# A change to a kernel

A Trainium2 kernel in raw Bass. Each change is traced through the code before it is run; then its result is given, and at the end why.

## The inputs

From the reference program:

~~~python
kernel_name = 'mk_vit_tower_postln_d1_tok_img256_r4_991035'
~~~

The reference program's inputs, by name, type and shape:

~~~text
x: float32 [16, 3, 128, 128]
L0_tok_conv_w: float32 [64, 3, 16, 16]
L0_tok_conv_b: float32 [64]
L0_tok_ln_w: float32 [64]
L0_tok_ln_b: float32 [64]
L0_tok_qkv_w: float32 [192, 64]
L0_tok_qkv_b: float32 [192]
L0_tok_proj_w: float32 [64, 64]
L0_tok_proj_b: float32 [64]
L0_tok_ff_w1: float32 [256, 64]
L0_tok_ff_b1: float32 [256]
L0_tok_ff_w2: float32 [64, 256]
L0_tok_ff_b2: float32 [64]
L0_attn_Wq: float32 [64, 64]
L0_attn_bq: float32 [64]
L0_attn_Wk: float32 [64, 64]
L0_attn_bk: float32 [64]
L0_attn_Wv: float32 [64, 64]
L0_attn_bv: float32 [64]
L0_attn_beta: float32 [2]
L0_ffn_ln1_w: float32 [64]
L0_ffn_ln2_w: float32 [64]
L0_ffn_wq: float32 [64, 64]
L0_ffn_wk: float32 [32, 64]
L0_ffn_wv: float32 [32, 64]
L0_ffn_wo: float32 [64, 64]
L0_ffn_router_w: float32 [8, 64]
L0_ffn_w1: float32 [8, 170, 64]
L0_ffn_w2: float32 [8, 64, 170]
L0_ffn_w3: float32 [8, 170, 64]
~~~

## The kernel

This version passes the check below. Parts that the changes do not touch are left out, as marked.

~~~python
from contextlib import ExitStack
import concourse.bass as bass
from concourse import mybir
ALU = mybir.AluOpType
ACT = mybir.ActivationFunctionType
AX = mybir.AxisListType.X
F32 = mybir.dt.float32
F32R = mybir.dt.float32r
BF16 = mybir.dt.bfloat16
P = 128
B, C, IMG, PATCH = 16, 3, 128, 16
GRID = IMG // PATCH
N = GRID * GRID
D = 64
HALF = 64
COLS = B * N * D // P
HC = COLS // 2
KCH = C * PATCH * PATCH // P
W8 = B // 2
HEADS, HD = 8, 8
FF = 256
FH, FHD, FKV = 4, 16, 2
NE, HID = 8, 170
CH = -(-NE * HID // P)
UPBUF = 3
def experts_of(chunk):
    return range(chunk * P // HID, min((chunk * P + P - 1) // HID, NE - 1) + 1)
DOWN_AT = [D * sum(len(experts_of(ch)) for ch in range(n)) for n in range(CH + 1)]
EPS = 1e-5
EPS_RMS = 1e-6
PACK_A = dict(ident=P, conv=KCH * D, conv_b=D, ones=P, pos=N, ln_w=1, ln_b=1)
PACK_B = dict(ff1=FF, ff1_b=2, ff2=2 * D, ff2_b=1, wq=P, wk=P, wv=P, proj=P, bq=1, bk=1, bv=1, bp=1,
              head_mask=HEADS // 2)
PACK_C = dict(aq=P, ak=P, av=P, abq=1, abk=1, abv=D, beta=2, cosines=2 * N,
              fq=P, fq_turned=P, fk=P, fk_turned=P, fv=2 * FKV * FHD, fo=P, router=NE, rope_cos=N, rope_sin=N,
              causal=2 * N, fhead_mask=FH // 2, rank=NE, ln1=1, ln2=1, centring=P)
PACK_D = dict(up=2 * CH * P)
PACK_E = dict(down=DOWN_AT[CH])
def width(pack):
    return sum(pack.values())
def columns(pack, name):
    at = 0
    for key, n in pack.items():
        if key == name:
            return slice(at, at + n)
        at += n
    raise KeyError(name)
def build(nc, x, pack_a, pack_b, pack_c, pack_d, pack_e, out):
    with ExitStack() as ctx:
        def sb(name, shape, dt=F32):
            return ctx.enter_context(nc.sbuf_tensor(name, shape, dt))
        made = {}
        def sem(name):
            if name not in made:
                made[name] = ctx.enter_context(nc.semaphore(name))
            return made[name]
        idle_bf = sb("idle_bf", [P, 512], BF16)
        PS = ctx.enter_context(nc.psum_tensor("PS", [P, 8, 512], F32))
        A = sb("pack_a_sb", [P, width(PACK_A)])
# ... lines 60 to 65 left out
        def a(name):
            return A[:, columns(PACK_A, name)]
        def b(name):
            return Bp[:, columns(PACK_B, name)]
        def c(name):
            return Cp[:, columns(PACK_C, name)]
# ... lines 72 to 76 left out
        patches = shared_p[:, :].rearrange("q (k c) -> q k c", k=2)
        x_patches = shared_f[:, :].rearrange("q (k c) -> q k c", k=2)
        means = sb("means", [P, DOWN_AT[CH] // D])
        squares = sb("squares", [P, COLS])
        normed = sb("normed", [P, COLS])
        sq_sums = sb("sq_sums", [P, 8])
        var = sb("var", [P, 8])
        rstd = sb("rstd", [P, 8])
        var_rms = sb("var_rms", [P, 8])
        rstd_rms = sb("rstd_rms", [P, 8])
        spare = sb("spare", [P, 1])
        minus_half = sb("minus_half", [P, 8])
        pos_b = sb("pos_b", [P, N])
        proj_bias = sb("proj_bias", [P, 1])
        h0 = sb("h0", [P, COLS])
        hidden = shared_f[:, :].rearrange("q (m s c) -> q m s c", m=2, s=2)
        f1 = sb("f1", [P, COLS])
        h2 = sb("h2", [P, COLS])
        h3 = sb("h3", [P, COLS])
        qf = sb("qf", [P, COLS])
        kf = sb("kf", [P, COLS])
        k_heads = shared_h[:, 0:W8 * 4 * N].rearrange("q (w h n) -> q w h n", w=W8, h=4)
        vo = sb("vo", [P, 2, W8, 4, 2, HD + 1])
        r1 = sb("r1", [P, W8, HEADS])
        top = sb("top", [P, 2, HEADS])
        shifted = sb("shifted", [P, 2, COLS])
# ... lines 103 to 106 left out
        k2 = sb("k2", [P, COLS])
        v2 = sb("v2", [P, W8, D + 1])
        s2 = sb("s2", [P, COLS])
        on = s2[:, :].rearrange("q (w d) -> q w d", d=D)
        s2_top = sb("s2_top", [P, W8])
        s2_shift = sb("s2_shift", [P, COLS])
        p2 = sb("p2", [P, 4, P])
        r2 = sb("r2", [P, W8])
        o2 = attended
        sum2 = h2
        h4 = sb("h4", [P, COLS])
        h4n = kf
        h4f = h0
        rope = shared_f[:, :].rearrange("q (k c) -> q k c", k=4)
        kr = sb("kr", [P, COLS])
        q3 = qf
        vo3 = sb("vo3", [P, 2, W8, FKV, 2, FHD + 1])
        k3_heads = shared_x[:, 0:W8 * 2 * N].rearrange("q (w h n) -> q w h n", w=W8, h=2)
        causal_bf = sb("causal_bf", [P, 2 * N], BF16)
        ident_bf = sb("ident_bf", [P, P], BF16)
        attended3 = attended
        h5 = f1
        h45 = attended
        h5n = normed
        parts = sb("parts", [P, W8, 2, N])
        xf = sb("xf", [P, 2, COLS], F32R)
        router_s = sb("router_s", [P, NE])
        router_hi = sb("router_hi", [P, NE], F32R)
        router_lo = sb("router_lo", [P, NE], F32R)
        gate = shared_f[:, 0:UPBUF * COLS].rearrange("q (k c) -> q k c", k=UPBUF)
        hh = shared_h[:, 0:CH * 2 * COLS].rearrange("q (c s t) -> q c s t", c=CH, s=2)
# ... lines 138 to 146 left out
        def tiles(t):
            return t[:, :].rearrange("q (t d) -> q t d", d=D)
        def half(t, g):
            return t[:, g * HC:(g + 1) * HC]
        def vo_part(h2, p, g):
            return vo[HALF * h2:HALF * h2 + HALF, p, 4 * g:4 * g + 4, :, h2, 0:HD]
        def vo3_part(h2, p, g):
            return vo3[HALF * h2:HALF * h2 + HALF, p, 4 * g:4 * g + 4, :, h2, 0:FHD]
        SCORE_BANKS1 = (6, 2)
        UP_BANKS = (3, 6, 0)
        DOWN_BANKS = (5, 2, 3, 4)
        block = ctx.enter_context(nc.Block())
        @block.sync
        def _(sp):
            def load_x(k):
                ch, ph = k // 2, k % 2
                rows = x[:, ch].rearrange("b (i r) w -> b i (r w)", i=GRID)[:, :, ph * 1024:(ph + 1) * 1024]
                sp.dma_start(x_sb[:, k, :], rows).then_inc(sem(f"x_loaded{k}"), 16)
            sp.dma_start(A[:, :], pack_a).then_inc(sem("pack_a_loaded"), 16)
            for k in range(KCH):
# ... lines 167 to 177 left out
        def _(pe):
            mm, tp = nc.tensor.matmul, nc.tensor.transpose
            ident = a("ident")
            def stay_awake(n, bank):
                for _ in range(n):
                    mm(PS[:, bank, :], idle_bf[:, 0:P], idle_bf[:, :], start=True, stop=True)
            def conv_transposes(k):
                pe.wait_ge(sem("x_grouped"), k + 1)
                if k >= 2:
                    pe.wait_ge(sem("patches_copied_act"), k - 1)
                    pe.wait_ge(sem("patches_copied_dve"), k - 1)
                for j in range(GRID):
                    t = tp(PS[:, 2 * (k % 2) + j // 4, (j % 4) * P:(j % 4 + 1) * P], x_patches[:, k % 2, j * P:(j + 1) * P], ident)
                    if j % 4 == 3:
                        t.then_inc(sem("patches_turned"), 1)
            def conv_products(k):
                pe.wait_ge(sem("patches_copied_act"), k + 1)
                pe.wait_ge(sem("patches_copied_dve"), k + 1)
                w = a("conv")[:, k * D:(k + 1) * D]
                if k == 0:
                    pe.wait_ge(sem("conv_centred"), 1)
                    mm(PS[:, 4, :].rearrange("q (j d) -> q j d", d=D), a("ones")[0:1, :],
                       a("conv_b")[0:1].unsqueeze(1).to_broadcast([1, GRID, D]), start=True, stop=False, skip_group_check=True)
                for j in range(GRID):
                    m = mm(PS[:, 4, j * D:(j + 1) * D], patches[:, k % 2, j * P:(j + 1) * P], w,
                           start=False, stop=(k == KCH - 1), skip_group_check=True)
                m.then_inc(sem("conv_summed"), 1)
            def ffn(name, src, u_banks):
                for g in range(2):
                    pe.wait_ge(sem(name + "_in"), g + 1)
                    for m in range(2):
                        for s in range(2):
                            r = slice(HALF * s, HALF * s + HALF)
                            t = mm(PS[:, u_banks[g] + s, m * HC:(m + 1) * HC], b("ff1")[r, m * P:(m + 1) * P],
                                   src[r, g * HC:(g + 1) * HC], start=True, stop=True)
                    t.then_inc(sem(name + "_up"), 1)
                for g in range(2):
                    pe.wait_ge(sem(name + "_gelu"), 2 * g + 2)
                    for s in range(2):
                        r = slice(HALF * s, HALF * s + HALF)
                        for m in range(2):
                            t = mm(PS[r, 6 + g, 0:HC], b("ff2")[:, m * D:(m + 1) * D],
                                   hidden[:, m, s, g * HC:(g + 1) * HC], start=(m == 0), stop=(m == 1))
                    t.then_inc(sem(name + "_down"), 1)
            def values(src, w, wide, bank, g):
                for u in (2 * g, 2 * g + 1):
                    at = (u % 2) * 2 * wide
                    t = mm(PS[:, bank, at:at + 2 * wide], src[:, u * P:(u + 1) * P], w, start=True, stop=True)
                return t
            pe.wait_ge(sem("idle_made"), 1)
            stay_awake(10, 7)
            pe.wait_ge(sem("pack_a_loaded"), 16)
            for k in range(KCH):
# ... lines 231 to 233 left out
            conv_products(KCH - 1)
            stay_awake(12, 7)
            for g in range(2):
                pe.wait_ge(sem("ln0_normed"), g + 1)
                for j in range(4 * g, 4 * g + 4):
                    for s in range(2):
                        r = slice(HALF * s, HALF * s + HALF)
                        t = mm(PS[r, 5, j * D:(j + 1) * D], normed[r, j * D:(j + 1) * D], ident[r, r],
                               start=True, stop=True)
            t.then_inc(sem("emb_turned"), 1)
            pe.wait_ge(sem("pack_b_loaded"), 16)
            mm(PS[:, 4, 0:1], b("proj"), b("bv"), start=True, stop=True).then_inc(sem("proj_bv"), 1)
            stay_awake(3, 7)
            ffn("ffn1", h0, (0, 2))
            for g in range(2):
                pe.wait_ge(sem("f1_ready"), g + 1)
                cols = slice(g * HC, (g + 1) * HC)
                mm(PS[:, 2 * g, 0:HC], b("wq"), f1[:, cols], start=True, stop=True).then_inc(sem("q1_mm"), 1)
                mm(PS[:, 2 * g + 1, 0:HC], b("wk"), f1[:, cols], start=True, stop=True).then_inc(sem("k1_mm"), 1)
                if g == 0:
                    pe.wait_ge(sem("proj_bias_made"), 1)
                values(f1, b("wv"), D, 4 + g, g).then_inc(sem("v1_mm"), 1)
            def scores1(w):
                if w % 4 == 0:
                    pe.wait_ge(sem("q1_act"), w // 4 + 1)
                    pe.wait_ge(sem("k1_act"), w // 4 + 1)
                    pe.wait_ge(sem("k1_dve"), w // 4 + 1)
                if w == 1:
                    pe.wait_ge(sem("q1_act"), 2)
                    pe.wait_ge(sem("kf_ready"), 2)
                if w >= 2:
                    pe.wait_ge(sem("att1_shifted"), w - 1)
                stay_awake(1, SCORE_BANKS1[w % 2])
                for s in range(2):
                    for hg in range(2):
                        rows = slice(HALF * s + 32 * hg, HALF * s + 32 * hg + 32)
                        t = mm(PS[HALF * s:HALF * s + HALF, SCORE_BANKS1[w % 2] + hg, 0:HC], qf[rows, w * N:(w + 1) * N],
                               k_heads[rows, w].rearrange("q h n -> q (h n)"), start=True, stop=True)
                t.then_inc(sem("att1_scores"), 1)
            def turn1(w):
                pe.wait_ge(sem("att1_shifted"), w + 1)
                if w >= 2:
                    pe.wait_ge(sem("att1_probs"), w - 1)
                for ch in range(4):
                    t = tp(PS[:, w % 2, ch * P:(ch + 1) * P], shifted[:, w % 2, ch * P:(ch + 1) * P], ident)
                t.then_inc(sem("att1_turned"), 1)
            def mix1(w):
                if w % 4 == 0:
                    pe.wait_ge(sem("v1_act"), w // 4 + 1)
                    pe.wait_ge(sem("v1_dve"), w // 4 + 1)
                pe.wait_ge(sem("att1_probs"), w + 1)
                wide = 2 * (HD + 1)
                for s in range(2):
                    r = slice(HALF * s, HALF * s + HALF)
                    for ch in range(4):
                        at = ((w % 4) * 4 + ch) * wide
                        t = mm(PS[r, 4 + w // 4, at:at + wide], probs[:, w % 2, ch * P + s * HALF:ch * P + (s + 1) * HALF],
                               vo[:, w % 2, (w // 2) * 2 + s, ch].rearrange("q e d -> q (e d)"), start=True, stop=True)
                t.then_inc(sem("att1_mixed"), 1)
            pe.wait_ge(sem("vo_made"), 1)
            for w in range(W8 + 2):
                if w < W8:
                    scores1(w)
                if 1 <= w <= W8:
                    turn1(w - 1)
                if w >= W8:
                    stay_awake(2, 6)
                if w >= 2:
                    mix1(w - 2)
            def mixed_to_features(name, bank, g):
                pe.wait_ge(sem(name + "_divided"), g + 1)
                for w in range(4 * g, 4 * g + 4):
                    for s in range(2):
                        r = slice(HALF * s, HALF * s + HALF)
                        t = mm(PS[r, bank, (w % 4) * N:(w % 4 + 1) * N], on[r, w, :], ident[r, r], start=True, stop=True)
                t.then_inc(sem(name + "_back"), 1)
            def project1(g):
                pe.wait_ge(sem("att1_ready"), g + 1)
                mm(PS[:, 2 + g, 0:HC], b("proj"), half(attended, g),
                   start=True, stop=True).then_inc(sem("proj_mm"), 1)
            for g in range(2):
                stay_awake(1 + g, 6)
                mixed_to_features("att1", g, g)
            for g in range(2):
                stay_awake(1, 6)
                project1(g)
            stay_awake(1, 6)
            ffn("ffn2", h2, (0, 4))
            pe.wait_ge(sem("pack_c_loaded"), 16)
            for g in range(2):
                pe.wait_ge(sem("h3_ready"), g + 1)
                cols = slice(g * HC, (g + 1) * HC)
                mm(PS[:, 4 * g, 0:HC], c("aq"), h3[:, cols], start=True, stop=True).then_inc(sem("q2_mm"), 1)
                mm(PS[:, 4 * g + 1, 0:HC], c("ak"), h3[:, cols], start=True, stop=True).then_inc(sem("k2_mm"), 1)
                pe.wait_ge(sem("v2_centred"), 2)
                values(h3, c("av"), D, 4 * g + 2, g).then_inc(sem("v2_mm"), 1)
                for u in (2 * g, 2 * g + 1):
                    t = mm(PS[:, 4 * g + 3, (u % 2) * P:(u % 2 + 1) * P], h3[:, u * P:(u + 1) * P], c("centring"),
                           start=True, stop=True)
                t.then_inc(sem("h3_turned"), 1)
            for g in range(2):
                pe.wait_ge(sem("q2_act"), g + 1)
                pe.wait_ge(sem("k2_dve"), g + 1)
                for w in range(4 * g, 4 * g + 4):
                    for s in range(2):
                        r = slice(HALF * s, HALF * s + HALF)
                        t = mm(PS[r, 4 * g, (w % 4) * N:(w % 4 + 1) * N], q2[r, w * N:(w + 1) * N],
                               k2[r, w * N:(w + 1) * N], start=True, stop=True)
                t.then_inc(sem("att2_scores"), 1)
            stay_awake(6, 1)
            for g in range(2):
                pe.wait_ge(sem("att2_shifted"), g + 1)
# ... lines 346 to 348 left out
            for g in range(2):
                pe.wait_ge(sem("v2_ready"), g + 1)
                pe.wait_ge(sem("att2_probs"), g + 1)
                for u in (2 * g, 2 * g + 1):
                    for s in range(2):
                        for p in range(2):
                            r = slice(HALF * p, HALF * p + HALF)
                            at = ((u % 2) * 2 + s) * (D + 1)
                            t = mm(PS[r, 4 * g + 2, at:at + D + 1], p2[r, u, s * HALF:(s + 1) * HALF],
                                   v2[r, 2 * u + s, :], start=True, stop=True)
                t.then_inc(sem("att2_mixed"), 1)
            stay_awake(17, 1)
            for g in range(2):
                pe.wait_ge(sem("h4n_ready"), g + 1)
# ... lines 363 to 365 left out
            for g in range(2):
                pe.wait_ge(sem("h4f_ready"), g + 1)
                cols = slice(g * HC, (g + 1) * HC)
                for n, name in enumerate(("fq", "fq_turned", "fk", "fk_turned")):
                    t = mm(PS[:, 1 + 4 * g + n // 2, (n % 2) * HC:(n % 2 + 1) * HC], c(name), h4f[:, cols],
                           start=True, stop=True)
                    if n % 2:
                        t.then_inc(sem("qk3_mm"), 1)
                values(h4f, c("fv"), FKV * FHD, 3 + 4 * g, g).then_inc(sem("v3_mm"), 1)
            def scores3(g):
                stay_awake(2, 4 * g)
                pe.wait_ge(sem("q3_ready"), g + 1)
                pe.wait_ge(sem("k3_ready"), g + 1)
                for w in range(4 * g, 4 * g + 4):
                    for s in range(2):
                        r = slice(HALF * s, HALF * s + HALF)
                        for hg in range(2):
                            rows = slice(HALF * s + 32 * hg, HALF * s + 32 * hg + 32)
                            at = PS[r, 4 * g + hg, (w % 4) * P:(w % 4 + 1) * P]
                            mm(at, ident_bf[:, r], causal_bf[:, :], start=True, stop=False)
                            t = mm(at, q3[rows, w * N:(w + 1) * N], k3_heads[rows, w].rearrange("q h n -> q (h n)"),
                                   start=False, stop=True)
                t.then_inc(sem("att3_scores"), 1)
            def turn3(i):
                if i >= 2:
                    pe.wait_ge(sem("att3_probs"), i - 1)
                    stay_awake(1, 2 + 4 * (i % 2))
                pe.wait_ge(sem("att3_shifted"), i + 1)
                for n in range(4):
                    t = tp(PS[:, 2 + 4 * (i % 2), n * P:(n + 1) * P], shifted[:, i % 2, n * P:(n + 1) * P], ident)
                t.then_inc(sem("att3_turned"), 1)
            def mix3(i):
                g, ch = i // 2, i % 2
                if ch == 0:
                    pe.wait_ge(sem("v3_ready"), g + 1)
                pe.wait_ge(sem("att3_probs"), i + 1)
                wide = 2 * (FHD + 1)
                for w in range(4 * g, 4 * g + 4):
                    for s in range(2):
                        r = slice(HALF * s, HALF * s + HALF)
                        at = ((w % 4) * FKV + ch) * wide
                        t = mm(PS[r, 3 + 4 * g, at:at + wide],
                               probs[:, i % 2, (w % 4) * P + s * HALF:(w % 4) * P + (s + 1) * HALF],
                               vo3[:, w % 2, (w // 2) * 2 + s, ch].rearrange("q e d -> q (e d)"), start=True, stop=True)
                t.then_inc(sem("att3_mixed"), 1)
            pe.wait_ge(sem("causal_made"), 1)
            pe.wait_ge(sem("ident_bf_made"), 1)
            for g in range(2):
# ... lines 414 to 419 left out
            for g in range(2):
                stay_awake(1, 0)
                mixed_to_features("att3", 2 + 4 * g, g)
            for g in range(2):
                pe.wait_ge(sem("att3_ready"), g + 1)
# ... lines 425 to 442 left out
            for s in range(2):
                for ch in range(CH):
# ... lines 445 to 447 left out
                    for v in range(2):
                        at = (2 * ch + v) * P
                        mm(PS[:, UP_BANKS[n % UPBUF] + v, :], up_hi[:, at:at + P], xf[:, s, :], start=True, stop=False)
                        t = mm(PS[:, UP_BANKS[n % UPBUF] + v, :], up_lo[:, at:at + P], xf[:, s, :], start=False, stop=True)
                        t.then_inc(sem("up_mm"), 1)
            pe.wait_ge(sem("down_centred"), 1)
            for n in range(8):
# ... lines 455 to 465 left out
                for ch in range(CH):
                    ex = experts_of(ch)
                    t = mm(PS[:, bank, ex[0] * D:(ex[-1] + 1) * D], hh[:, ch, s, tok],
                           down_w[:, DOWN_AT[ch]:DOWN_AT[ch + 1]],
                           start=(ch == 0), stop=(ch == CH - 1), skip_group_check=True)
                t.then_inc(sem("down_mm"), 1)
        @block.scalar
        def _(act):
            f = nc.scalar.activation
            for k in range(KCH):
                act.wait_ge(sem("patches_turned"), 2 * k + 1)
                if k >= 2:
                    act.wait_ge(sem("conv_summed"), k - 1)
                f(patches[:, k % 2, 0:512], PS[:, 2 * (k % 2), :], ACT.Copy).then_inc(sem("patches_copied_act"), 1)
            def squares_of(name, ready, count, src):
                for g in range(2):
                    act.wait_ge(sem(ready), count[g])
                    f(half(squares, g), half(src, g), ACT.Square).then_inc(sem(name + "_squared"), 1)
            def gelus(name, u_banks):
                for g in range(2):
                    act.wait_ge(sem(name + "_up"), g + 1)
                    for m in range(2):
                        f(hidden[:, m, :, g * HC:(g + 1) * HC],
                          PS[:, u_banks[g]:u_banks[g] + 2, m * HC:(m + 1) * HC],
                          ACT.Gelu_apprx_tanh, bias=b("ff1_b")[:, m:m + 1]).then_inc(sem(name + "_gelu"), 1)
            squares_of("ln0", "conv_summed", (KCH, KCH), PS[:, 4, :])
            act.wait_ge(sem("pack_b_loaded"), 16)
            gelus("ffn1", (0, 2))
            for g in range(2):
                act.wait_ge(sem("ffn1_down"), g + 1)
                f(half(f1, g), PS[:, 6 + g, 0:HC], ACT.Identity, bias=b("ff2_b")).then_inc(sem("f1_ready"), 1)
            for g in range(2):
                ws = slice(4 * g, 4 * g + 4)
                cols = slice(g * HC, (g + 1) * HC)
                act.wait_ge(sem("q1_mm"), g + 1)
                f(half(qf, g), PS[:, 2 * g, 0:HC], ACT.Identity, bias=b("bq")).then_inc(sem("q1_act"), 1)
                act.wait_ge(sem("kf_ready"), g + 1)
                for h in (2, 3):
                    t = f(k_heads[:, ws, h, :], half(kf, g).rearrange("q (w n) -> q w n", n=N), ACT.Copy,
                          scale=b("head_mask")[:, h:h + 1])
                t.then_inc(sem("k1_act"), 1)
                if g == 0:
                    act.wait_ge(sem("vo_made"), 1)
                act.wait_ge(sem("v1_mm"), g + 1)
                src = PS[HALF:P, 4 + g, 0:HC].rearrange("q (t c e d) -> q t c e d", t=4, c=4, e=2)
                for h2_ in range(2):
                    t = f(vo_part(h2_, 1, g), src[:, :, :, h2_, :], ACT.Copy)
                t.then_inc(sem("v1_act"), 1)
            scale1 = float(HD) ** -0.5
            for w in range(W8):
                act.wait_ge(sem("att1_turned"), w + 1)
                if w >= 2:
                    act.wait_ge(sem("att1_mixed"), w - 1)
                f(probs[:, w % 2, :], PS[:, w % 2, :], ACT.Exp, scale=scale1).then_inc(sem("att1_probs"), 1)
            for g in range(2):
                act.wait_ge(sem("att1_back"), g + 1)
                f(half(attended, g), PS[:, g, 0:HC], ACT.Copy).then_inc(sem("att1_ready"), 1)
            gelus("ffn2", (0, 4))
            act.wait_ge(sem("pack_c_loaded"), 16)
            for g in range(2):
                ws = slice(4 * g, 4 * g + 4)
                cols = slice(g * HC, (g + 1) * HC)
                act.wait_ge(sem("q2_mm"), g + 1)
                f(half(q2, g), PS[:, 4 * g, 0:HC], ACT.Identity, bias=c("abq")).then_inc(sem("q2_act"), 1)
            for g in range(2):
                act.wait_ge(sem("att2_turned"), g + 1)
                f(p2[:, 2 * g:2 * g + 2, :], PS[:, 4 * g + 1, 0:HC].rearrange("q (u n) -> q u n", n=P),
                  ACT.Exp).then_inc(sem("att2_probs"), 1)
            squares_of("ln1", "ln1_in", (1, 2), sum2)
            for g in range(2):
                act.wait_ge(sem("h4_turned"), g + 1)
                f(half(h4f, g), PS[:, 4 * g, 0:HC], ACT.Copy, scale=c("ln1")).then_inc(sem("h4f_ready"), 1)
            for g in range(2):
                act.wait_ge(sem("v3_mm"), g + 1)
                if g == 0:
                    act.wait_ge(sem("vo3_made"), 1)
                for h2_ in range(2):
                    for p in range(2):
                        src = PS[HALF * p:HALF * (p + 1), 3 + 4 * g, 0:P].rearrange(
                            "q (t c d) -> q t c d", t=4, c=FKV)
                        t = f(vo3_part(h2_, p, g), src, ACT.Copy)
                t.then_inc(sem("v3_ready"), 1)
                act.wait_ge(sem("kr_ready"), g + 1)
                for h in range(2):
                    t = f(k3_heads[:, 4 * g:4 * g + 4, h, :], half(kr, g).rearrange("q (w n) -> q w n", n=N),
                          ACT.Copy, scale=c("fhead_mask")[:, h:h + 1])
                t.then_inc(sem("k3_ready"), 1)
            scale3 = float(FHD) ** -0.5
            for i in range(4):
                act.wait_ge(sem("att3_turned"), i + 1)
                if i >= 2:
                    act.wait_ge(sem("att3_mixed"), i - 1)
                f(probs[:, i % 2, :], PS[:, 2 + 4 * (i % 2), :], ACT.Exp, scale=scale3).then_inc(sem("att3_probs"), 1)
            for g in range(2):
                act.wait_ge(sem("att3_back"), g + 1)
                f(half(attended3, g), PS[:, 2 + 4 * g, 0:HC], ACT.Copy).then_inc(sem("att3_ready"), 1)
            squares_of("rms2", "h5_ready", (1, 2), h5)
            act.wait_ge(sem("parts_turned"), 1)
            f(xf[:, 0, :], PS[:, 1, :], ACT.Copy).then_inc(sem("xf_ready"), 1)
            act.wait_ge(sem("logits_read"), 1)
            f(small["exp"][:, :, :], small["shift"][:, :, :], ACT.Exp).then_inc(sem("router_exp"), 1)
            for n in range(2 * CH):
                act.wait_ge(sem("up_mm"), 2 * n + 1)
                if n >= UPBUF:
                    act.wait_ge(sem("hh_ready"), n - UPBUF + 1)
                f(gate[:, n % UPBUF, :], PS[:, UP_BANKS[n % UPBUF], :], ACT.Silu).then_inc(sem("gated"), 1)
            for s in range(2):
                act.wait_ge(sem("h6_ready"), s + 1)
                f(half(squares, s).rearrange("q (u d) -> q u d", d=D), h6[:, :, s, :], ACT.Square).then_inc(sem("lnf_squared"), 1)
        @block.gpsimd
        def _(pool):
            g_ = nc.gpsimd
            g_.memset(idle_bf[:, :], 0.0).then_inc(sem("idle_made"), 1)
            g_.memset(minus_half[:, :], -0.5).then_inc(sem("minus_half_made"), 1)
            g_.memset(v2[:, :, D:D + 1], 1.0).then_inc(sem("v2_ones"), 1)
            g_.memset(vo[:, :, :, :, :, :], 0.0).then_inc(sem("vo_zero"), 1)
            for h2_ in range(2):
                pool.wait_ge(sem("vo_zero"), h2_ + 1)
                g_.memset(vo[HALF * h2_:HALF * h2_ + HALF, :, :, :, h2_, HD:HD + 1], 1.0).then_inc(sem("vo_zero"), 1)
            pool.wait_ge(sem("vo_zero"), 3)
            g_.memset(spare[:, 0:1], 0.0).then_inc(sem("vo_made"), 1)
            def powers(name, dst=rstd, src=var):
                for g in range(2):
                    pool.wait_ge(sem(name + "_var"), g + 1)
                    g_.tensor_tensor(dst[:, 4 * g:4 * g + 4], src[:, 4 * g:4 * g + 4],
                                     minus_half[:, 4 * g:4 * g + 4], ALU.pow).then_inc(sem(name + "_rstd"), 1)
            pool.wait_ge(sem("minus_half_made"), 1)
            powers("ln0")
            g_.memset(vo3[:, :, :, :, :, :], 0.0).then_inc(sem("vo3_zero"), 1)
            for h2_ in range(2):
                pool.wait_ge(sem("vo3_zero"), h2_ + 1)
                g_.memset(vo3[HALF * h2_:HALF * h2_ + HALF, :, :, :, h2_, FHD:FHD + 1], 1.0).then_inc(sem("vo3_zero"), 1)
            pool.wait_ge(sem("vo3_zero"), 3)
            g_.memset(spare[:, 0:1], 0.0).then_inc(sem("vo3_made"), 1)
            pool.wait_ge(sem("pack_c_loaded"), 16)
            g_.tensor_scalar(router_s[:, :], c("router"), c("ln2"), None, ALU.mult).then_inc(sem("router_s"), 1)
            pool.wait_ge(sem("router_s"), 1)
            g_.tensor_copy(router_hi[:, :], router_s[:, :]).then_inc(sem("router_h"), 1)
            pool.wait_ge(sem("router_h"), 1)
            g_.tensor_tensor(router_lo[:, :], router_s[:, :], router_hi[:, :].bitcast(F32),
                             ALU.subtract).then_inc(sem("router_made"), 1)
            g_.tensor_copy(causal_bf[:, :], c("causal")).then_inc(sem("causal_made"), 1)
            g_.tensor_copy(ident_bf[:, :], a("ident")).then_inc(sem("ident_bf_made"), 1)
            pool.wait_ge(sem("up_w_loaded"), 16)
            g_.tensor_scalar(up_w[:, :], up_w[:, :], c("ln2"), None, ALU.mult).then_inc(sem("up_scaled"), 1)
            pool.wait_ge(sem("up_scaled"), 1)
            g_.tensor_copy(up_hi[:, :], up_w[:, :]).then_inc(sem("up_h"), 1)
            pool.wait_ge(sem("up_h"), 1)
            g_.tensor_tensor(up_lo[:, :], up_w[:, :], up_hi[:, :].bitcast(F32), ALU.subtract).then_inc(sem("up_split"), 1)
            powers("rms1", rstd_rms, var_rms)
            powers("ln1")
            for g in range(2):
                pool.wait_ge(sem("rope_q"), g + 1)
                g_.tensor_tensor(half(q3, g), half(rope[:, 0], g), half(rope[:, 1], g), ALU.add).then_inc(sem("q3_ready"), 1)
            powers("rms2")
            pool.wait_ge(sem("h5_ready"), 2)
            g_.tensor_tensor(h45[:, :], h4[:, :], h5[:, :], ALU.add).then_inc(sem("h45_ready"), 1)
            powers("lnf")
        @block.vector
        def _(ve):
            v = nc.vector
            def centre(name, w, n):
                blocks = w.rearrange("q (n d) -> q n d", d=D)
                v.reduce_sum(means[:, 0:n], blocks, AX).then_inc(sem(name + "_sum"), 1)
                ve.wait_ge(sem(name + "_sum"), 1)
                return v.scalar_tensor_tensor(out=blocks, in0=means[:, 0:n].unsqueeze(2).to_broadcast([P, n, D]),
                                              scalar=-1.0 / D, in1=blocks, op0=ALU.mult, op1=ALU.add)
            def sum_squares(name, g):
                ve.wait_ge(sem(name + "_squared"), g + 1)
                v.reduce_sum(sq_sums[:, 4 * g:4 * g + 4], tiles(squares)[:, 4 * g:4 * g + 4], AX)\
                    .then_inc(sem(name + "_sq_sum"), 1)
            def variance(name, g, dst, factor, eps):
                ts = slice(4 * g, 4 * g + 4)
                v.tensor_scalar(dst[:, ts], sq_sums[:, ts], factor, eps, ALU.mult, ALU.add).then_inc(sem(name + "_var"), 1)
            def scale(name, g, dst, src, by):
                ts = slice(4 * g, 4 * g + 4)
                ve.wait_ge(sem(name + "_rstd"), g + 1)
                return v.tensor_tensor(tiles(dst)[:, ts], tiles(src)[:, ts], by[:, ts].unsqueeze(2).to_broadcast([P, 4, D]),
                                       ALU.mult)
            def normalise(name, src, dst, eps):
                for g in range(2):
                    sum_squares(name, g)
                for g in range(2):
                    ve.wait_ge(sem(name + "_sq_sum"), g + 1)
                    variance(name, g, var, 1.0 / D, eps)
                for g in range(2):
                    scale(name, g, dst, src, rstd).then_inc(sem(name + "_normed"), 1)
            def group(k):
                ve.wait_ge(sem(f"x_loaded{k}"), 16)
                if k >= 2:
                    ve.wait_ge(sem("patches_turned"), 2 * k - 2)
                v.tensor_copy(x_patches[:, k % 2, :].rearrange("q (j r w) -> q j r w", j=GRID, r=8),
                              x_sb[:, k, :].rearrange("q (r j w) -> q j r w", r=8, j=GRID)).then_inc(sem("x_grouped"), 1)
# ... lines 659 to 678 left out
                                       op0=ALU.mult, op1=ALU.add).then_inc(sem("ffn1_in"), 1)
# ... lines 680 to 694 left out
            for g in range(2):
# ... lines 696 to 700 left out
                for h in (0, 1):
                    t = v.tensor_scalar(k_heads[:, ws, h, :], half(kf, g).rearrange("q (w n) -> q w n", n=N),
                                        b("head_mask")[:, h:h + 1], None, ALU.mult)
                t.then_inc(sem("k1_dve"), 1)
                if g == 0:
                    ve.wait_ge(sem("vo_made"), 1)
                ve.wait_ge(sem("v1_mm"), g + 1)
                src = PS[0:HALF, 4 + g, 0:HC].rearrange("q (t c e d) -> q t c e d", t=4, c=4, e=2)
                for h2_ in range(2):
                    t = v.tensor_copy(vo_part(h2_, 0, g), src[:, :, :, h2_, :])
                t.then_inc(sem("v1_dve"), 1)
            def shift(name, rows, n):
                ve.wait_ge(sem(name + "_scores"), n + 1 if name == "att1" else n // 2 + 1)
                if n >= 2:
                    ve.wait_ge(sem(name + "_turned"), n - 1)
                tops = top[:, n % 2, :].rearrange("q (b h) -> q b h", b=2)
                v.reduce_max(tops, rows, AX).then_inc(sem(name + "_top"), 1)
                ve.wait_ge(sem(name + "_top"), n + 1)
                v.tensor_tensor(shifted[:, n % 2, :].rearrange("q (b h n) -> q b h n", b=2, n=N), rows,
                                tops.unsqueeze(3).to_broadcast([P, 2, 4, N]), ALU.subtract)\
                    .then_inc(sem(name + "_shifted"), 1)
            def divide(name, bank, g, heads, size):
                ve.wait_ge(sem(name + "_mixed"), (4 if name == "att1" else 2) * (g + 1))
                mix = PS[:, bank, 0:4 * heads * (size + 1)].rearrange("q (w h d) -> q w h d", w=4, h=heads)
                rec = r1[:, 4 * g:4 * g + 4, 0:heads]
                v.reciprocal(rec, mix[:, :, :, size]).then_inc(sem(name + "_recip"), 1)
                ve.wait_ge(sem(name + "_recip"), g + 1)
                v.tensor_tensor(on[:, 4 * g:4 * g + 4, :].rearrange("q w (h d) -> q w h d", h=heads), mix[:, :, :, 0:size],
                                rec.unsqueeze(3).to_broadcast([P, 4, heads, size]), ALU.mult)\
                    .then_inc(sem(name + "_divided"), 1)
            for w in range(W8):
                banks = SCORE_BANKS1[w % 2]
                shift("att1", PS[:, banks:banks + 2, 0:HC].rearrange("q b (h n) -> q b h n", n=N), w)
                if w == 6:
                    divide("att1", 4, 0, HEADS, HD)
            divide("att1", 5, 1, HEADS, HD)
            ve.wait_ge(sem("proj_bias_made"), 1)
            for g in range(2):
                ve.wait_ge(sem("proj_mm"), g + 1)
                v.scalar_tensor_tensor(out=half(h2, g), in0=PS[:, 2 + g, 0:HC], scalar=proj_bias[:, 0:1],
                                       in1=half(h0, g), op0=ALU.add, op1=ALU.add).then_inc(sem("ffn2_in"), 1)
            for g in range(2):
                ve.wait_ge(sem("ffn2_down"), g + 1)
                v.scalar_tensor_tensor(out=half(h3, g), in0=PS[:, 6 + g, 0:HC], scalar=b("ff2_b"),
                                       in1=half(h2, g), op0=ALU.add, op1=ALU.add).then_inc(sem("h3_ready"), 1)
            for g in range(2):
                cols = slice(g * HC, (g + 1) * HC)
# ... lines 748 to 750 left out
                v.tensor_tensor(v2[:, 4 * g:4 * g + 4, 0:D], PS[:, 4 * g + 2, 0:HC].rearrange("q (t d) -> q t d", d=D),
                                c("abv").unsqueeze(1).to_broadcast([P, 4, D]), ALU.add).then_inc(sem("v2_ready"), 1)
            ve.wait_ge(sem("bias_made"), 1)
            for g in range(2):
# ... lines 755 to 828 left out
            def spread(name):
                return few[name][:, :].unsqueeze(2).to_broadcast([P, 8, NE])
# ... lines 831 to 836 left out
            v.tensor_tensor(small["shift"][:, :, :], logits, spread("top"), ALU.subtract).then_inc(sem("logits_read"), 1)
            def top_of(dst, src):
                return lambda: v.reduce_max(few[dst][:, :], small[src][:, :, :], AX)
            def pair(dst, x0, x1, op):
                return lambda: v.tensor_tensor(small[dst][:, :, :], small[x0][:, :, :], x1, op)
            def few_pair(dst, x0, x1, op):
                return lambda: v.tensor_tensor(few[dst][:, :], few[x0][:, :], few[x1][:, :], op)
# ... lines 844 to 905 left out
def layouts(np, t):
    def w(name):
        return np.asarray(t[name])
    def both(m):
        return np.concatenate([m, m], axis=0)
    def diag(m):
        n = m.shape[1]
        z = np.zeros((P, 2 * n), np.float32)
        z[:D, :n] = m
        z[D:, n:] = m
        return z
    def col(vec):
        return both(vec.reshape(D, 1))
    def row(vec):
        return np.broadcast_to(vec.reshape(1, -1), (P, vec.size))
    def pack(names, parts):
        assert {k: v.shape[1] for k, v in parts.items()} == names, \
            {k: v.shape for k, v in parts.items() if v.shape[1] != names.get(k)}
        return np.ascontiguousarray(np.concatenate([parts[k] for k in names], axis=1))
# ... lines 925 to 936 left out
        ff1=both(w("L0_tok_ff_w1").T), ff1_b=w("L0_tok_ff_b1").reshape(2, P).T,
# ... lines 938 to 953 left out
    causal = np.where(n[:, None] >= n[None, :], 0.0, -1e30).astype(np.float32)
    pack_c = pack(PACK_C, dict(
# ... lines 956 to 961 left out
        rope_cos=both(np.tile(cos, (FH, 1))), rope_sin=both(np.tile(sign * sin, (FH, 1))),
        causal=both(np.tile(causal, (1, 2))),
# ... lines 964 to 978 left out
def kernel(**inputs):
# ... lines 980 to 984 left out
    for name, arr in layouts(np, inputs).items():
        arrays[name + "_dram"] = arr
        args.append(nc.dram_tensor(name + "_dram", arr.shape, mybir.dt.from_np(arr.dtype), kind="ExternalInput").ap())
    args.append(nc.dram_tensor("out_dram", (B, N, D), F32, kind="ExternalOutput").ap())
# ... lines 989 to 992 left out
~~~

## The check

Each version is built for the chip and then run in the instruction-level simulator with its race detector on. The run must end, and the outputs must be finite and agree with the reference within bounds. A version can fail by a data race, a semaphore race, a deadlock, NaN or inf, wrong values, a read of memory that it has not written, or a refusal by the build. The simulator fills memory that was never written with NaN and refuses most reads of bytes that still belong to an earlier tile.

## Change 1, to the kernel above

~~~diff
--- before.py
+++ after.py
@@ -86,6 +86,7 @@
         rstd_rms = sb("rstd_rms", [P, 8])
         spare = sb("spare", [P, 1])
         minus_half = sb("minus_half", [P, 8])
+        table_use = sb("table_use", [P, 1])
         pos_b = sb("pos_b", [P, N])
         proj_bias = sb("proj_bias", [P, 1])
         h0 = sb("h0", [P, COLS])
@@ -122,7 +123,7 @@
         q3 = qf
         vo3 = sb("vo3", [P, 2, W8, FKV, 2, FHD + 1])
         k3_heads = shared_x[:, 0:W8 * 2 * N].rearrange("q (w h n) -> q w h n", w=W8, h=2)
-        causal_bf = sb("causal_bf", [P, 2 * N], BF16)
+        causal_bf = sb("causal_bf", [P, 8 * N], BF16)
         ident_bf = sb("ident_bf", [P, P], BF16)
         attended3 = attended
         h5 = f1
@@ -202,15 +203,15 @@
                     m = mm(PS[:, 4, j * D:(j + 1) * D], patches[:, k % 2, j * P:(j + 1) * P], w,
                            start=False, stop=(k == KCH - 1), skip_group_check=True)
                 m.then_inc(sem("conv_summed"), 1)
-            def ffn(name, src, u_banks):
-                for g in range(2):
-                    pe.wait_ge(sem(name + "_in"), g + 1)
-                    for m in range(2):
-                        for s in range(2):
-                            r = slice(HALF * s, HALF * s + HALF)
-                            t = mm(PS[:, u_banks[g] + s, m * HC:(m + 1) * HC], b("ff1")[r, m * P:(m + 1) * P],
-                                   src[r, g * HC:(g + 1) * HC], start=True, stop=True)
+            def ffn_up(name, src, u_banks, g):
+                pe.wait_ge(sem(name + "_in"), g + 1)
+                for m in range(2):
+                    for s in range(2):
+                        r = slice(HALF * s, HALF * s + HALF)
+                        t = mm(PS[:, u_banks[g] + m, s * HC:(s + 1) * HC], b("ff1")[r, m * P:(m + 1) * P],
+                               src[r, g * HC:(g + 1) * HC], start=True, stop=True)
                     t.then_inc(sem(name + "_up"), 1)
+            def ffn_down(name):
                 for g in range(2):
                     pe.wait_ge(sem(name + "_gelu"), 2 * g + 2)
                     for s in range(2):
@@ -244,7 +245,9 @@
             pe.wait_ge(sem("pack_b_loaded"), 16)
             mm(PS[:, 4, 0:1], b("proj"), b("bv"), start=True, stop=True).then_inc(sem("proj_bv"), 1)
             stay_awake(3, 7)
-            ffn("ffn1", h0, (0, 2))
+            for g in range(2):
+                ffn_up("ffn1", h0, (0, 2), g)
+            ffn_down("ffn1")
             for g in range(2):
                 pe.wait_ge(sem("f1_ready"), g + 1)
                 cols = slice(g * HC, (g + 1) * HC)
@@ -290,16 +293,6 @@
                         t = mm(PS[r, 4 + w // 4, at:at + wide], probs[:, w % 2, ch * P + s * HALF:ch * P + (s + 1) * HALF],
                                vo[:, w % 2, (w // 2) * 2 + s, ch].rearrange("q e d -> q (e d)"), start=True, stop=True)
                 t.then_inc(sem("att1_mixed"), 1)
-            pe.wait_ge(sem("vo_made"), 1)
-            for w in range(W8 + 2):
-                if w < W8:
-                    scores1(w)
-                if 1 <= w <= W8:
-                    turn1(w - 1)
-                if w >= W8:
-                    stay_awake(2, 6)
-                if w >= 2:
-                    mix1(w - 2)
             def mixed_to_features(name, bank, g):
                 pe.wait_ge(sem(name + "_divided"), g + 1)
                 for w in range(4 * g, 4 * g + 4):
@@ -311,14 +304,25 @@
                 pe.wait_ge(sem("att1_ready"), g + 1)
                 mm(PS[:, 2 + g, 0:HC], b("proj"), half(attended, g),
                    start=True, stop=True).then_inc(sem("proj_mm"), 1)
-            for g in range(2):
-                stay_awake(1 + g, 6)
-                mixed_to_features("att1", g, g)
-            for g in range(2):
-                stay_awake(1, 6)
-                project1(g)
-            stay_awake(1, 6)
-            ffn("ffn2", h2, (0, 4))
+            pe.wait_ge(sem("vo_made"), 1)
+            for w in range(W8):
+                scores1(w)
+                if w >= 1:
+                    turn1(w - 1)
+                if w >= 2:
+                    mix1(w - 2)
+            turn1(W8 - 1)
+            mix1(W8 - 2)
+            mixed_to_features("att1", 0, 0)
+            mix1(W8 - 1)
+            project1(0)
+            stay_awake(2, 7)
+            mixed_to_features("att1", 1, 1)
+            ffn_up("ffn2", h2, (4, 0), 0)
+            project1(1)
+            stay_awake(1, 7)
+            ffn_up("ffn2", h2, (4, 0), 1)
+            ffn_down("ffn2")
             pe.wait_ge(sem("pack_c_loaded"), 16)
             for g in range(2):
                 pe.wait_ge(sem("h3_ready"), g + 1)
@@ -376,16 +380,15 @@
                 stay_awake(2, 4 * g)
                 pe.wait_ge(sem("q3_ready"), g + 1)
                 pe.wait_ge(sem("k3_ready"), g + 1)
-                for w in range(4 * g, 4 * g + 4):
-                    for s in range(2):
-                        r = slice(HALF * s, HALF * s + HALF)
-                        for hg in range(2):
+                for hg in range(2):
+                    mm(PS[:, 4 * g + hg, :], ident_bf[:, :], causal_bf[:, :], start=True, stop=True, skip_group_check=True)
+                    for w in range(4 * g, 4 * g + 4):
+                        for s in range(2):
                             rows = slice(HALF * s + 32 * hg, HALF * s + 32 * hg + 32)
-                            at = PS[r, 4 * g + hg, (w % 4) * P:(w % 4 + 1) * P]
-                            mm(at, ident_bf[:, r], causal_bf[:, :], start=True, stop=False)
-                            t = mm(at, q3[rows, w * N:(w + 1) * N], k3_heads[rows, w].rearrange("q h n -> q (h n)"),
-                                   start=False, stop=True)
-                t.then_inc(sem("att3_scores"), 1)
+                            t = mm(PS[HALF * s:HALF * s + HALF, 4 * g + hg, (w % 4) * P:(w % 4 + 1) * P],
+                                   q3[rows, w * N:(w + 1) * N], k3_heads[rows, w].rearrange("q h n -> q (h n)"),
+                                   start=False, stop=True, skip_group_check=True)
+                    t.then_inc(sem("att3_scores"), 1)
             def turn3(i):
                 if i >= 2:
                     pe.wait_ge(sem("att3_probs"), i - 1)
@@ -483,12 +486,14 @@
                     f(half(squares, g), half(src, g), ACT.Square).then_inc(sem(name + "_squared"), 1)
             def gelus(name, u_banks):
                 for g in range(2):
-                    act.wait_ge(sem(name + "_up"), g + 1)
                     for m in range(2):
+                        act.wait_ge(sem(name + "_up"), 2 * g + m + 1)
                         f(hidden[:, m, :, g * HC:(g + 1) * HC],
-                          PS[:, u_banks[g]:u_banks[g] + 2, m * HC:(m + 1) * HC],
+                          PS[:, u_banks[g] + m, :].rearrange("q (s c) -> q s c", s=2),
                           ACT.Gelu_apprx_tanh, bias=b("ff1_b")[:, m:m + 1]).then_inc(sem(name + "_gelu"), 1)
             squares_of("ln0", "conv_summed", (KCH, KCH), PS[:, 4, :])
+            act.wait_ge(sem("minus_half_made"), 1)
+            f(table_use[:, :], minus_half[:, 0:1], ACT.Gelu_apprx_tanh)
             act.wait_ge(sem("pack_b_loaded"), 16)
             gelus("ffn1", (0, 2))
             for g in range(2):
@@ -520,7 +525,7 @@
             for g in range(2):
                 act.wait_ge(sem("att1_back"), g + 1)
                 f(half(attended, g), PS[:, g, 0:HC], ACT.Copy).then_inc(sem("att1_ready"), 1)
-            gelus("ffn2", (0, 4))
+            gelus("ffn2", (4, 0))
             act.wait_ge(sem("pack_c_loaded"), 16)
             for g in range(2):
                 ws = slice(4 * g, 4 * g + 4)
@@ -604,7 +609,8 @@
             pool.wait_ge(sem("router_h"), 1)
             g_.tensor_tensor(router_lo[:, :], router_s[:, :], router_hi[:, :].bitcast(F32),
                              ALU.subtract).then_inc(sem("router_made"), 1)
-            g_.tensor_copy(causal_bf[:, :], c("causal")).then_inc(sem("causal_made"), 1)
+            g_.tensor_copy(causal_bf[:, :].rearrange("q (t n) -> q t n", t=4),
+                           c("causal").unsqueeze(1).to_broadcast([P, 4, 2 * N])).then_inc(sem("causal_made"), 1)
             g_.tensor_copy(ident_bf[:, :], a("ident")).then_inc(sem("ident_bf_made"), 1)
             pool.wait_ge(sem("up_w_loaded"), 16)
             g_.tensor_scalar(up_w[:, :], up_w[:, :], c("ln2"), None, ALU.mult).then_inc(sem("up_scaled"), 1)
@@ -710,7 +716,7 @@
                     t = v.tensor_copy(vo_part(h2_, 0, g), src[:, :, :, h2_, :])
                 t.then_inc(sem("v1_dve"), 1)
             def shift(name, rows, n):
-                ve.wait_ge(sem(name + "_scores"), n + 1 if name == "att1" else n // 2 + 1)
+                ve.wait_ge(sem(name + "_scores"), n + 1)
                 if n >= 2:
                     ve.wait_ge(sem(name + "_turned"), n - 1)
                 tops = top[:, n % 2, :].rearrange("q (b h) -> q b h", b=2)
~~~

### Trace

**Step 1. The hunks.**
- New SBUF tensor `table_use` [P, 1] F32.
- `causal_bf` goes from 2*N = 128 to 8*N = 512 BF16 columns.
- `ffn` splits into `ffn_up`/`ffn_down`. The bank is now `u_banks[g] + m`, the column half is `s`, and `_up` rises once per m.
- ffn1 is called in the same order on banks (0, 2).
- The attention 1 tail is reordered; ffn2 moves to banks (4, 0); filler matmuls go to bank 7.
- `scores3`: one 512-column mask matmul per bank, then eight accumulating products; `att3_scores` rises per `hg`.
- `gelus` waits per m and reads one bank; an extra Gelu goes into `table_use`.
- Pool fills four copies of the causal mask.
- `shift` waits `n + 1` for both names.

**Step 2. FFN layout and counts.** COLS = 16*64*64/128 = 512 and HC = 256. For g=0, m=0 the PE writes bank u+0, columns 0:256 (s=0) and 256:512 (s=1), then `_up` = 1. With m=1 bank u+1 fills and `_up` = 2. For g=1 the counts are 3 and 4. ScalarE waits `2 * g + m + 1`, giving 1, 2, 3, 4. It reads `PS[:, u_banks[g] + m, :]` as [P, 2, 256] into `hidden[:, m, :, g*HC:...]`, also [P, 2, 256], with s in the same place. Could the PE write a bank being read? While bank u+0 is read the PE writes bank u+1 or the other pair. The down matmuls still wait for 2 and 4 gelus, and there are two per g. Counts and layout agree.

**Step 3. The extra Gelu.** Who wrote `minus_half`? Pool's memset, which increments `minus_half_made`, and ScalarE waits for 1 first. The only increment is that one, and Pool's own wait on it is unaffected. `table_use` is written once in full and never read. Operands are SBUF, legal for ScalarE. SBUF growth is 768 + 4 bytes per partition, small.

**Step 4. Attention 1 loop end.** At w=7 the PE issues scores1(7), turn1(6), mix1(5); then turn1(7), mix1(6), `mixed_to_features("att1", 0, 0)`, mix1(7). Does the early feature turn hit bank 0 while Exp(6) reads it? mix1(6) waits `att1_probs` >= 7, and Exp(6) was the last reader of bank 0. Exp(7) reads bank 1. Is `on[:, 0:4]` written? `att1_divided` >= 1 comes from the divide after shift(6). That divide needs `att1_mixed` >= 4, met by mix1(3), issued at w=5. No cycle: shift(7) follows it on VectorE and turn1(7) waits for shift(7), whose scores are already issued.

**Step 5. Projection and banks 1 to 3.** project1(0) waits `att1_ready` >= 1. ScalarE sets it after Exp(7), which needs `att1_turned` 8 and `att1_mixed` 6, both issued. It writes bank 2, last read by shift(7), and turn1(7) waited `att1_shifted` >= 8. The filler in bank 7 follows shift(6), the last reader there, by the same wait. mixed_to_features g=1 writes bank 1; mix1(7) waited `att1_probs` >= 8, closing Exp(7)'s read. project1(1) writes bank 3 after shift(7) while VectorE may still read bank 2; the banks differ.

**Step 6. ffn2 on banks 4, 5, then 0, 1.** For g=0 bank 4 was read by divide 0 and bank 5 by divide 1. Is divide 1 finished? mixed_to_features g=1 waits `att1_divided` >= 2, and it precedes this `ffn_up` on the PE. For g=1, banks 0 and 1 are read by the two `attended` copies. project1(1) waits `att1_ready` >= 2, so both have finished. `gelus("ffn2", (4, 0))` matches these banks.

**Step 7. Can the interleaved waits deadlock?** `ffn_up` g=0 needs `ffn2_in` >= 1. VectorE reaches that line after divide 1, which needs `att1_mixed` = 8, and then needs `proj_mm` = 1; both are issued before. `ffn2_in` = 2 needs project1(1), which precedes `ffn_up` g=1. h2 columns 0:256 are read while columns 256:512 are written, so those are disjoint. The gelus write `hidden` only after both `attended` copies in ScalarE order, as before.

**Step 8. After ffn2.** The q2 and k2 matmuls with g=0 write banks 0 and 1, which now hold the g=1 up products. Could gelu g=1 still read them? `ffn_down` waits `ffn2_gelu` >= 4 at g=1 and is earlier on the PE. For g=1, banks 4 and 5 were read by the g=0 gelus, covered by the same wait. Down products in 6 and 7 are read before `h3_ready` 2.

**Step 9. Mask operand.** The copy takes [P, 128] broadcast to [P, 4, 128] into [P, 4, 128], SBUF to SBUF on Pool, legal. `causal_made` and `ident_bf_made` are waited before scores3. The identity product gives row q of `causal_bf` on partition q. Formerly `ident_bf[:, r]` gave the same rows for each half, and every 128-column block now repeats the mask. The output is 512 fp32, exactly one bank.

**Step 10. Accumulation.** Does a start=False product add or overwrite? The mask matmul clears the bank and sets every column in all four quadrants. The Trainium skill's page "PSUM — Partial Sum Buffer" says a matmul without `first_mm` adds where the bit is set, and that `last_mm` has no effect. The products cover disjoint 128-column blocks on 64 partitions, each once, and none starts again. Row tiles: within bank 4g+hg, s=0 uses rows 32*hg into partitions 0:64, and s=1 uses rows 64+32*hg into 64:128. Each quadrant therefore sees one partial row tile after the full-array mask. The full-to-partial change also occurred before, and the TensorE page states that matmuls start and end in program order. No collision is shown.

**Step 11. The finer `att3_scores`.** Counts are 2g+hg+1, so 1 to 4; shift waits n+1. Does n read only bank 4g+ch? The call is left out. The layout is fixed by mix3: `probs` block w%4 for all four windows of g with KV group ch = i%2. scores3 puts rows 32*hg, hence heads 2hg and 2hg+1, for four windows in bank 4g+hg. One 512-column shift is therefore bank 4g+ch, complete at n+1. While VectorE reads bank 4g, the PE fills 4g+1. For g=1 the `q3_ready` and `k3_ready` waits stay ahead of the mask matmuls and products in banks 4 and 5.

**Step 12. Weighing.** No fault follows from the printed lines. The riskiest new access is `ffn_up` g=0 writing bank 5, which divide 1 reads; `pe.wait_ge(sem(name + "_divided"), g + 1)` with g=1 closes it. The leftover risk is the unprinted att3 shift call or an unprinted wait on a changed count. The forecast is a pass.

Verdict before the run: it passes the check (chance of passing: 88 in 100).

### Result

The version failed with a data race.

~~~text
PsumBankConflict: PSUM bank conflict (core 0): PE WRITE(PS) and the earlier PE WRITE(PS) both use PSUM bank 0, partitions 0-31, and nothing orders them: the earlier instruction is PE instruction #140 and engine PE is only synchronized with PE instructions through #135. PSUM collision: two Tensor Engine matmuls from different row tiles (stationary operands at SBUF partitions 0 and 64, tiling mode 64x128) write the same PSUM bank quadrant (partitions 0-127 and 0-127) without ordering. The PE array runs different row tiles of one tiling mode concurrently; on trn2 this is NRT error 1004 (PSUM_COLLISION) at 4 or more fp32 columns per matmul and silently wrong sums at 1-2 columns.
Prior Instruction I-242 :  PE Matmult wait:S[ffn1_in]>=1 out=[dt.float32@PS_set:[[4096, 128], [1, 256]]] in=[dt.float32@h0_set:[[512, 64], [1, 256]], dt.float32@pack_b_sb_set:[[907, 64], [1, 128]]] start_tensor_calc=True stop_tensor_calc=True tile_size=(64, 128) tile_position=(0, 0) 
Current Instruction I-243 :  PE Matmult out=[dt.float32@PS_set+256:[[4096, 128], [1, 256]]] in=[dt.float32@h0_set+32768:[[512, 64], [1, 256]], dt.float32@pack_b_sb_set+58048:[[907, 64], [1, 128]]] start_tensor_calc=True stop_tensor_calc=True tile_size=(64, 128) tile_position=(64, 0)  update:S[ffn1_up]++1
~~~

## Trying a fix

The message names I-242 and I-243, the first two matmuls of `ffn_up("ffn1", ...)` with g=0 and m=0. I-242 has s=0, tile position (0, 0), columns 0:256 of bank 0; I-243 has s=1, tile position (64, 0), columns 256:512. Both write all 128 partitions. The change from `u_banks[g] + s` to `u_banks[g] + m` put two row tiles in one bank; queue order does not keep them apart. Step 2 weighed only PE against ScalarE. The repair needs a completion wait between the tiles. Restoring the old banks would let gelu m=0 read banks that m=1 still writes. A new semaphore per call exhausts the supply, so `_up` carries the extra count, three per g, and `gelus` follows. The same function mends `ffn2`.

~~~diff
--- before.py
+++ after.py
@@ -206,10 +206,15 @@
             def ffn_up(name, src, u_banks, g):
                 pe.wait_ge(sem(name + "_in"), g + 1)
-                for m in range(2):
-                    for s in range(2):
-                        r = slice(HALF * s, HALF * s + HALF)
+                for s in range(2):
+                    r = slice(HALF * s, HALF * s + HALF)
+                    if s == 1:
+                        pe.wait_ge(sem(name + "_up"), 3 * g + 1)
+                    for m in range(2):
                         t = mm(PS[:, u_banks[g] + m, s * HC:(s + 1) * HC], b("ff1")[r, m * P:(m + 1) * P],
                                src[r, g * HC:(g + 1) * HC], start=True, stop=True)
-                    t.then_inc(sem(name + "_up"), 1)
+                        if s == 1:
+                            t.then_inc(sem(name + "_up"), 1)
+                    if s == 0:
+                        t.then_inc(sem(name + "_up"), 1)
             def ffn_down(name):
                 for g in range(2):
@@ -488,5 +493,5 @@
                 for g in range(2):
                     for m in range(2):
-                        act.wait_ge(sem(name + "_up"), 2 * g + m + 1)
+                        act.wait_ge(sem(name + "_up"), 3 * g + m + 2)
                         f(hidden[:, m, :, g * HC:(g + 1) * HC],
                           PS[:, u_banks[g] + m, :].rearrange("q (s c) -> q s c", s=2),
~~~

Both s=0 products finish before `_up` reaches 3g+1, and the PE waits for that before any s=1 product, so no two row tiles overlap in a bank. Counts per call are 1 to 6: PE waits for 1 and 4, ScalarE for 2, 3, 5 and 6, each marking a complete bank. No semaphore is added. The wait rests on earlier PE work alone. What remains is a fault the first one hid, or an unprinted wait on `_up`. Chance of passing: 86 in 100.

The patched version passed the check.

The run confirms that ordering the row tiles removes the reported fault and that the `_up` counts match; the patched version was not run on a chip. The patch cures the fault for `ffn1` and `ffn2`, giving up overlap between the two row tiles. "Restoring the old banks would let gelu m=0 read banks" still being written holds only if `_up` marks each m; one count per g would prevent it, so a completion wait between the tiles is not the only repair. No printed line shows that a new semaphore per call would exhaust the supply.

## Why change 1 failed

The rule is on the Trainium skill's page "PSUM — Partial Sum Buffer": two TensorE writes from different row tiles of one mode may not meet unordered in one bank and quadrant, even at disjoint columns. Before the change, `+ s` in the bank index gave each row tile its own bank. A chip would be harmed: the page gives error 1004 at 4 or more fp32 columns per matmul, and these have 256.

The trace in hindsight. Step 2 went wrong. It asked only whether "the PE write a bank being read", never setting one PE matmul against the next. Its own layout, with both values of s in bank u+0, already held the collision, and the slice `r` on both operands beside the output `PS[:, ...]` showed it.

Step 10 put the row-tile question to `scores3`, where s=0 and s=1 write partitions 0:64 and 64:128, and correctly closed it there. The same question was not put to `ffn_up`. Its appeal to program order concerned the full-array mask ahead of the products; that order would be no protection between row tiles.

Step 12 therefore named the wrong riskiest access, and its "No fault follows from the printed lines" was false. The patched version passed with the finer `_up` signalling and the new `scores3` kept.

To carry over. When a change alters the PSUM bank or column of matmuls whose operands are slices of fewer than 128 partitions, list row tile, bank and output partitions for each pair that no completion wait separates. Two row tiles of one mode must not share a bank and quadrant unordered, even at disjoint columns.
